# A change to a kernel

A Trainium2 kernel in Tile for eight cores. Each change is traced through the code before it is run; then its result is given, and at the end why.

## The inputs

From the reference program:

~~~python
kernel_name = 'mk_cond_seq_d1_seqx_r2_dfc1d5'
~~~

The reference program's inputs, by name, type and shape, before any split over the cores:

~~~text
x: bfloat16 [64, 128, 1024]
cond_2048: bfloat16 [64, 1024]
L0_cond_W_ada: bfloat16 [2048, 1024]
L0_cond_b_ada: bfloat16 [2048]
L0_cond_Wq: bfloat16 [1024, 1024]
L0_cond_Wkd: bfloat16 [256, 1024]
L0_cond_Wku: bfloat16 [256, 256]
L0_cond_Wvu: bfloat16 [256, 256]
L0_cond_Wo: bfloat16 [1024, 1024]
~~~

## The kernel

This version passes the check below.

~~~python
import numpy as np
import ml_dtypes
import concourse.bass as bass
from concourse import mybir
from concourse.libnrt import PhysicalAddress, get_dma_mask_from_physical, logical_to_physical_core_id
BF = mybir.dt.bfloat16
F32 = mybir.dt.float32
ACT = mybir.ActivationFunctionType
ALU = mybir.AluOpType
AX = mybir.AxisListType.X
GROUPS = [list(range(8))]
NB = 8
U = 2
EPS = 1e-05
def input_shard_spec():
    c8 = ("core_a", "core_b", "hbm")
    return {
        "x": (c8, None, None),
        "L0_cond_W_ada": (c8, None),
        "L0_cond_b_ada": (c8,),
        "L0_cond_Wq": (None, c8),
        "L0_cond_Wo": (c8, None),
    }
def _tables():
    bf = ml_dtypes.bfloat16
    freqs = 1.0 / np.float32(10000.0) ** (np.arange(0, 64, 2, dtype=np.float32) / np.float32(64))
    ang = np.arange(128, dtype=np.float32)[None, :] * freqs[:, None]
    cos = np.tile(np.cos(ang), (4, 1)).astype(bf)
    sin = np.tile(np.sin(ang), (4, 1)).astype(bf)
    neg = np.zeros((128, 4, 128), np.float32)
    for p in range(128):
        if p % 32 < 4:
            neg[p, p % 32, :] = -1.0
    return np.concatenate(
        [np.eye(128, dtype=np.float32).astype(bf), cos, sin, neg.reshape(128, 512).astype(bf)], axis=1
    )
def route(lg, node4):
    me = logical_to_physical_core_id(lg, node4, trn_type="TRN2")
    to = logical_to_physical_core_id(lg - lg % 8, node4, trn_type="TRN2")
    pa = PhysicalAddress.from_phys(to)
    return get_dma_mask_from_physical(me, to), pa.pnc, pa.rid
def kernel(tc, ins, outs):
    nc = tc.nc
    x, cond = ins["x"], ins["cond_2048"]
    w_ada, b_ada = ins["L0_cond_W_ada"], ins["L0_cond_b_ada"]
    wq, wkd = ins["L0_cond_Wq"], ins["L0_cond_Wkd"]
    wku, wvu, wo = ins["L0_cond_Wku"], ins["L0_cond_Wvu"], ins["L0_cond_Wo"]
    out = outs[0]
    tab_d = nc.inline_tensor(_tables())
    with (
        tc.sbuf_pool(name="const", bufs=1) as cp,
        tc.sbuf_pool(name="work", bufs=2) as wp,
        tc.tile_pool(name="psQ", bufs=2, space=bass.MemoryType.PSUM) as psQ,
        tc.tile_pool(name="psO", bufs=2, space=bass.MemoryType.PSUM) as psO,
        tc.tile_pool(name="dram", bufs=1, space=bass.MemoryType.DRAM) as dp,
    ):
        sp_cm = tc.sbuf_pool(name="stage", bufs=1)
        sp = sp_cm.__enter__()
        rank0 = nc.sync.partition_id() == 0
        def qmm(shape, dt=F32):
            return psQ.tile(shape, dt, name="q", tag="q")
        def omm(shape, dt=F32):
            return psO.tile(shape, dt, name="o", tag="o")
        psP_cm = tc.tile_pool(name="psP", bufs=4, space=bass.MemoryType.PSUM)
        psP = psP_cm.__enter__()
        def pmm(shape, dt=F32):
            return psP.tile(shape, dt, name="pp", tag="pp")
        def smm(shape, dt=F32):
            return psS.tile(shape, dt, name="S", tag="S")
        tab = cp.tile([128, 896], BF, name="tab")
        ident_t = cp.tile([128, 128], BF, name="ident")
        ident = ident_t[:]
        negsel = tab[:, 256:768].rearrange("p (j s) -> p j s", j=4)
        ones = cp.tile([128, 64], BF, name="ones")
        epst = cp.tile([128, 1], F32, name="epst")
        cond_s = sp.tile([128, 512], BF, name="cond_s")
        ada_s = sp.tile([128, 2, 1024], BF, name="ada_s")
        b_s = sp.tile([1, 256], BF, name="b_s")
        wq_s = sp.tile([128, 8, 128], BF, name="wq_s")
        wq_mine = [sp.tile([128, n], BF, name=f"wq_mine{i}") for i, n in enumerate((256, 256, 512))]
        wkd_s = sp.tile([128, 2, 1024], BF, name="wkd_s")
        wku_s = sp.tile([128, 2, 256], BF, name="wku_s")
        wvu_s = sp.tile([128, 2, 256], BF, name="wvu_s")
        wo_s = sp.tile([128, 1024], BF, name="wo_s")
        xs = [cp.tile([128, 1024], BF, name=f"x{b}") for b in range(NB)]
        zw = cp.tile([128, 128], BF, name="zw")
        nc.vector.memset(zw[:], 0.0)
        nc.scalar.dma_start(out=ident, in_=tab_d[:, 0:128])
        nc.sync.dma_start(out=cond_s[:], in_=cond[:, :].rearrange("b (h k) -> (b h) k", h=2))
        nc.sync.dma_start(out=ada_s[:, 0], in_=w_ada[0:128, :])
        nc.scalar.dma_start(out=ada_s[:, 1], in_=w_ada[128:256, :])
        nc.scalar.preload_act_table_set("natural_log_exp_and_others")
        nc.sync.dma_start(out=b_s[:], in_=b_ada[:].rearrange("(o k) -> o k", o=1))
        for g in range(4):
            nc.sync.dma_start(
                out=wq_s[32 * g : 32 * g + 32], in_=wq[256 * g : 256 * g + 256, :].rearrange("(b i) k -> i b k", b=8)
            )
        nc.sync.dma_start(out=xs[0][:], in_=x[0, :, :])
        nc.sync.dma_start(out=xs[1][:], in_=x[1, :, :])
        nc.sync.dma_start(out=wkd_s[:, 0], in_=wkd[0:128, :])
        nc.gpsimd.memset(ones[:], 1.0)
        nc.gpsimd.memset(epst[:], EPS)
        mtz = []
        for i in range(2):
            z = cp.tile([128, 128], BF, name=f"mtz{i}")
            nc.gpsimd.memset(z[:], 0.0)
            mtz.append(z)
        man = tc.manual_schedule(engines={mybir.EngineType.PE, mybir.EngineType.DVE, mybir.EngineType.Activation})
        man.__enter__()
        def tp8(dst, src):
            for kc in range(8):
                nc.tensor.transpose(dst[:, kc * 128 : kc * 128 + 128], src[:, kc * 128 : kc * 128 + 128], ident)
        condT = sp.tile([128, 8, 64], BF, name="condT")
        adaT = [sp.tile([128, 8, 128], BF, name=f"adaT{r}") for r in range(2)]
        warm_ps = pmm([128, 512])
        def warm(n):
            for i in range(n):
                nc.tensor.matmul(warm_ps[:, 0:128], lhsT=zw[:], rhs=zw[:], start=True, stop=True)
        warm(24)
        t = pmm([128, 1024], BF)
        for kk in range(4):
            nc.tensor.transpose(t[:, kk * 128 : kk * 128 + 128], cond_s[:, kk * 128 : kk * 128 + 128], ident)
        nc.vector.tensor_copy(
            condT[:].rearrange("p (h k) b -> p k b h", h=2), t[:, 0:512].rearrange("p (k b h) -> p k b h", k=4, h=2)
        )
        pr = pmm([128, 512])
        for r in range(2):
            for hh in range(2):
                t = (pmm if r == 0 else omm)([128, 1024], BF)
                for kk in range(4):
                    kc = hh * 4 + kk
                    nc.tensor.transpose(t[:, kk * 128 : kk * 128 + 128], ada_s[:, r, kc * 128 : kc * 128 + 128], ident)
                dst = adaT[r][:, hh * 4 : hh * 4 + 4, :]
                tv = t[:, 0:512].rearrange("p (k o) -> p k o", k=4)
                if hh == 0:
                    nc.scalar.copy(dst, tv)
                else:
                    nc.vector.tensor_copy(dst, tv)
        for r in range(2):
            o = pr[:, r * 64 : r * 64 + 64]
            for kc in range(8):
                nc.tensor.matmul(o, lhsT=adaT[r][:, kc, :], rhs=condT[:, kc, :], start=(kc == 0), stop=False)
            mm = nc.tensor.matmul(o, lhsT=b_s[:, r * 128 : r * 128 + 128], rhs=ones[0:1, 0:64], start=False, stop=True)
        pdone = mm
        wqt = [pmm([128, 1024], BF), qmm([128, 1024], BF)]
        for blk in range(8):
            nc.tensor.transpose(wqt[blk // 4][:, blk % 4 * 128 : blk % 4 * 128 + 128], wq_s[:, blk, :], ident)
        for i in range(2):
            nc.scalar.copy(wq_mine[i][:], wqt[0][:, i * 256 : i * 256 + 256])
        xhs, hTs, Q, B, lnt = {}, {}, {}, {}, {}
        def bn_half(b, s, end=True):
            if s == 0:
                st = wp.tile([128, 2, 6], F32, name="st", bufs=3)
                mv = wp.tile([128, 2], F32, name="mv", bufs=3)
                rs = wp.tile([128, 1], F32, name="rs", bufs=3)
                lnt[b] = mv, rs, st
            mv, rs, st = lnt[b]
            nc.vector.bn_stats(st[:, s, :], xs[b][:, s * 512 : s * 512 + 512])
            return bn_end(b) if s == 1 and end else None
        def bn_end(b):
            mv, rs, st = lnt[b]
            return nc.vector.bn_aggr(mv[:], st[:])
        def bn(b):
            bn_half(b, 0)
            return bn_half(b, 1)
        def rstd(b):
            mv, rs, _ = lnt[b]
            nc.scalar.activation(rs[:], mv[:, 1:2], ACT.Ln, bias=epst[:])
            nc.scalar.activation(rs[:], rs[:], ACT.Exp, scale=-0.5)
        def xhat(b):
            mv, rs, _ = lnt.pop(b)
            xh = xhs[b] = wp.tile([128, 1024], BF, name="xh", bufs=3)
            nc.vector.tensor_scalar(xh[:], xs[b][:], mv[:, 0:1], rs[:], op0=ALU.subtract, op1=ALU.mult)
        proj = cp.tile([128, 8, 2, 8], F32, name="proj")
        mod = cp.tile([128, 8, 2, 8], F32, name="mod")
        pcopy = nc.vector.tensor_copy(proj[:].rearrange("p s r b -> p r s b"), pr[:, 0:128].rearrange("p (r s b) -> p r s b", r=2, s=8))
        bn_half(0, 0)
        nc.vector.tensor_copy(wq_mine[2][:], wqt[1][:, 0:512])
        gate = bn_half(0, 1)
        modw = mod[:].rearrange("p s r b -> p s (r b)")
        wqT = [cp.tile([128, 8, n, 128], BF, name=f"wqT{i}") for i, n in enumerate((2, 2, 4))]
        wqd = [w[:].rearrange("p r c m -> p r (c m)") for w in wqT]
        with tc.collective(replica_groups=GROUPS, shared_outs=[modw] + wqd, sems=4) as cc:
            inc = cc.remote_dma_broadcast_einops(
                modw, proj[:].rearrange("p s r b -> p s (r b)"), remote_sem=cc.sems[0], rearrange="R P S F -> S P R F"
            )
            incs = [
                cc.remote_dma_broadcast_einops(wqd[h], wq_mine[h][:], remote_sem=cc.sems[1 + h], repeat="R p f -> S p R f")
                for h in range(3)
            ]
            cc.wait_inc(cc.sems[0], inc, acquire=[modw])
            for h in range(3):
                cc.wait_inc(cc.sems[1 + h], incs[h], acquire=[wqd[h]])
        def late_load(out, in_, after):
            ld = nc.sync.dma_start(out=out, in_=in_)
            tc.add_manual_dep(
                ld.ins, after.ins.name,
                mybir.DependencyInfo(mybir.DependencyClass.Sync, mybir.DependencyReason.DATA), reason="exchange first",
            )
        late_load(wkd_s[:, 1], wkd[128:256, :], pdone)
        warm(8)
        rstd(0)
        late_load(wku_s[:], wku[:, :].rearrange("(r p) k -> p r k", p=128), gate)
        late_load(wvu_s[:], wvu[:, :].rearrange("(r p) k -> p r k", p=128), gate)
        late_load(tab[:, 0:768], tab_d[:, 128:896], gate)
        late_load(xs[2][:], x[2, :, :], gate)
        late_load(wo_s[:], wo[:, :], gate)
        for b in range(3, NB):
            late_load(xs[b][:], x[b, :, :], gate)
        wkdT = cp.tile([128, 8, 256], BF, name="wkdT")
        wkuT = cp.tile([128, 2, 2, 4, 32], BF, name="wkuT")
        wvuT = cp.tile([128, 2, 256], BF, name="wvuT")
        woT = cp.tile([128, 8, 8, 128], BF, name="woT")
        modf = mod[:].rearrange("p R r b -> p (R r) b")
        modA = cp.tile([128, 8, 8], F32, name="modA")
        modB = modf[:, 8:16, :]
        def wkd_prep(r):
            t = pmm([128, 1024], BF)[:]
            tp8(t, wkd_s[:, r, :])
            tv = t.rearrange("p (k o) -> p k o", k=8)
            nc.scalar.copy(wkdT[:, :, r * 128 : r * 128 + 128], tv)
        def wkv_prep():
            t = pmm([128, 1024], BF)[:]
            for r in range(2):
                for c in range(2):
                    lo = (c * 2 + r) * 128
                    nc.tensor.transpose(t[:, lo : lo + 128], wku_s[:, r, c * 128 : c * 128 + 128], ident)
                    nc.tensor.transpose(t[:, 512 + lo : 640 + lo], wvu_s[:, r, c * 128 : c * 128 + 128], ident)
            for c in range(2):
                nc.vector.tensor_copy(
                    wkuT[:, c].rearrange("p f g i -> p g f i"),
                    t[:, c * 256 : c * 256 + 256].rearrange("p (g f i) -> p g f i", g=4, f=2),
                )
            nc.vector.tensor_copy(wvuT[:], t[:, 512:1024].rearrange("p (c o) -> p c o", c=2))
        wo_mine = sp.tile([128, 8, 128], BF, name="wo_mine")
        wop = sp.tile([128, 8, 4, 32], BF, name="wop")
        def wo_perm():
            wv = wo_s[:].rearrange("p (g j f i) -> p f j g i", g=4, j=4, f=2)
            for f in range(2):
                nc.gpsimd.tensor_copy(wop[:, f * 4 : f * 4 + 4], wv[:, f])
        def wo_gather():
            t = omm([128, 1024], BF)
            tp8(t, wop[:].rearrange("p c g i -> p (c g i)"))
            nc.scalar.copy(wo_mine[:], t[:].rearrange("p (c n) -> p c n", c=8))
            dst = woT[:].rearrange("p r c n -> p r (c n)")
            with tc.collective(replica_groups=GROUPS, shared_outs=[dst], sems=1) as cc:
                inc = cc.remote_dma_broadcast_einops(
                    dst, wo_mine[:].rearrange("p c n -> p (c n)"), remote_sem=cc.sems[0], repeat="R p f -> S p R f"
                )
                cc.wait_inc(cc.sems[0], inc, acquire=[dst])
        def tr_pe1(b, mk):
            hTs[b] = wp.tile([128, 8, 128], BF, name="hT")
            t = mk([128, 1024], BF)
            tp8(t, xhs[b][:])
            return t
        def tr_mod1(b, t):
            for kc in range(8):
                nc.scalar.activation(
                    hTs[b][:, kc, :], t[:, kc * 128 : kc * 128 + 128], ACT.Identity,
                    scale=modA[:, kc, b : b + 1], bias=modB[:, kc, b : b + 1],
                )
        def tr(b, mk=qmm):
            tr_mod1(b, tr_pe1(b, mk))
        def tr_pe(b, mk, cut=4):
            hTs[b] = wp.tile([128, 8, 128], BF, name="hT")
            ts = [mk([128, 1024], BF), mk([128, 1024], BF)]
            for kc in range(8):
                i, k = (0, kc) if kc < cut else (1, kc - cut)
                nc.tensor.transpose(ts[i][:, k * 128 : k * 128 + 128], xhs[b][:, kc * 128 : kc * 128 + 128], ident)
            return ts
        def tr_mod(b, ts, cut=4):
            for kc in range(8):
                i, k = (0, kc) if kc < cut else (1, kc - cut)
                src, dst = ts[i][:, k * 128 : k * 128 + 128], hTs[b][:, kc, :]
                if i == 0:
                    nc.vector.tensor_scalar(dst, src, modA[:, kc, b : b + 1], modB[:, kc, b : b + 1], op0=ALU.mult, op1=ALU.add)
                else:
                    nc.scalar.activation(dst, src, ACT.Identity, scale=modA[:, kc, b : b + 1], bias=modB[:, kc, b : b + 1])
        def q_mm(b, h, jj):
            alloc(b)
            if jj == 0:
                qps[b, h] = qmm([128, 512])
            w = wqT[jj] if h == 0 else wqT[2][:, :, 2 * jj : 2 * jj + 2]
            for f in range(2):
                c0 = (f * 2 + jj) * 128
                for kc in range(8):
                    nc.tensor.matmul(
                        qps[b, h][:, c0 : c0 + 128], lhsT=w[:, kc, f, :], rhs=hTs[b][:, kc, :], start=(kc == 0), stop=(kc == 7)
                    )
            if jj == 1:
                nc.scalar.copy(Q[b]["q"][:, :, 2 * h : 2 * h + 2, :], qps.pop((b, h))[:].rearrange("p (f j t) -> p f j t", f=2, j=2))
        qps = {}
        def q_j(b, h):
            q_mm(b, h, 0), q_mm(b, h, 1)
        def kd(b):
            alloc(b)
            ps = qmm([128, 512])
            for r in range(2):
                for kc in range(8):
                    nc.tensor.matmul(
                        ps[:, r * 128 : r * 128 + 128], lhsT=wkdT[:, kc, r * 128 : r * 128 + 128],
                        rhs=hTs[b][:, kc, :], start=(kc == 0), stop=(kc == 7),
                    )
            nc.scalar.copy(Q[b]["ckv"][:], ps[:, 0:256].rearrange("p (r t) -> p r t", r=2))
        def alloc(b):
            if b in Q:
                return
            Q[b] = dict(
                q=wp.tile([128, 2, 5, 128], BF, name="q_s", bufs=3),
                ckv=wp.tile([128, 2, 128], BF, name="ckv"),
                v=wp.tile([128, 256], BF, name="v_s", bufs=3),
                c=wp.tile([128, 2, 5, 128], BF, name="cq", bufs=3),
                s=wp.tile([128, 2, 5, 128], BF, name="sq", bufs=3),
                r=wp.tile([128, 2, 5, 128], BF, name="qr", bufs=3),
            )
        def kv(b):
            ckv = Q[b]["ckv"]
            ps = qmm([128, 512])
            for f in range(2):
                for c in range(2):
                    nc.tensor.matmul(
                        ps[:, f * 128 : f * 128 + 128], lhsT=wkuT[:, c, f].rearrange("p g i -> p (g i)"),
                        rhs=ckv[:, c, :], start=(c == 0), stop=(c == 1),
                    )
            for c in range(2):
                nc.tensor.matmul(ps[:, 256:512], lhsT=ckv[:, c, :], rhs=wvuT[:, c, :], start=(c == 0), stop=(c == 1))
            nc.scalar.copy(Q[b]["q"][:, :, 4, :], ps[:, 0:256].rearrange("p (f t) -> p f t", f=2))
            nc.scalar.copy(Q[b]["v"][:], ps[:, 256:512])
        def rope(b, lo, hi):
            q, c, s_, r = (Q[b][k][:, :, lo:hi] for k in "qcsr")
            cosb = tab[:, 0:128].unsqueeze(1).unsqueeze(1).to_broadcast([128, 2, hi - lo, 128])
            sinb = tab[:, 128:256].unsqueeze(1).unsqueeze(1).to_broadcast([128, 2, hi - lo, 128])
            nc.vector.tensor_tensor(c, q, cosb, op=ALU.mult)
            nc.vector.tensor_tensor(s_, q, sinb, op=ALU.mult)
            nc.vector.tensor_tensor(r[:, 0], c[:, 0], s_[:, 1], op=ALU.subtract)
            nc.vector.tensor_tensor(r[:, 1], c[:, 1], s_[:, 0], op=ALU.add)
        def sc(b):
            qr = Q[b]["r"]
            S = smm([128, 4, 4, 128])
            for j in range(4):
                for f in range(2):
                    for g in range(4):
                        p = slice(32 * g, 32 * g + 32)
                        nc.tensor.matmul(
                            S[:, g, j, :], lhsT=qr[p, f, j, :], rhs=qr[p, f, 4, :],
                            start=(f == 0), stop=(f == 1), tile_position=(32 * g, 0),
                        )
            mz = mtz[b % 2]
            nc.vector.reduce_max(mz[:].rearrange("p (g j) -> p g j", g=4)[:, :, 0:4], S[:], axis=AX)
        def mtr(b):
            t = qmm([128, 1024], BF)
            nc.tensor.transpose(t[:, 0:128], mtz[b % 2][:], ident)
            mT = B[b, "m"] = wp.tile([128, 128], BF, name="mT")
            nc.vector.tensor_copy(mT[:], t[:, 0:128])
        def stx(b):
            qr, mT = Q[b]["r"], B[b, "m"]
            ST = smm([128, 4, 4, 128])
            for f in range(2):
                for g in range(4):
                    p = slice(32 * g, 32 * g + 32)
                    nc.tensor.matmul(
                        ST[:, g].rearrange("p j t -> p (j t)"), lhsT=qr[p, f, 4, :],
                        rhs=qr[p, f, 0:4, :].rearrange("p j t -> p (j t)"),
                        start=(f == 0), stop=(f == 1), tile_position=(32 * g, 0),
                    )
            for j in range(4):
                for g in range(4):
                    p = slice(32 * g, 32 * g + 32)
                    nc.tensor.matmul(
                        ST[:, g, j, :], lhsT=negsel[p, j, :], rhs=mT[p, :],
                        start=False, stop=(j == 3), tile_position=(32 * g, 0), skip_group_check=True,
                    )
            P = B[b, "P"] = wp.tile([128, 4, 512], BF, name="P")
            STf = ST[:].rearrange("p g j t -> p g (j t)")
            for cs in (slice(0, 256), slice(256, 512)) if b == NB - 1 else (slice(0, 512),):
                nc.scalar.activation(P[:, :, cs], STf[:, :, cs], ACT.Exp, scale=0.125)
        def pv(b):
            v_s, P = Q[b]["v"], B[b, "P"]
            sums = omm([128, 512])
            for g in range(4):
                nc.tensor.matmul(
                    sums[32 * g : 32 * g + 32, :], lhsT=ones[:, 0:32], rhs=P[:, g, :],
                    start=True, stop=True, tile_position=(0, 32 * g),
                )
            if b == NB - 2:
                Ys = [qmm([128, 512])[:] for _ in range(2)]
            else:
                Y = smm([128, 4, 512])
                Ys = [Y[:, 0], Y[:, 1]]
            for dh in range(2):
                for g in range(4):
                    nc.tensor.matmul(
                        Ys[dh][32 * g : 32 * g + 32, :], lhsT=v_s[:, g * 64 + dh * 32 : g * 64 + dh * 32 + 32],
                        rhs=P[:, g, :], start=True, stop=True, tile_position=(0, 32 * g),
                    )
            lns = wp.tile([128, 512], F32, name="lns")
            nc.scalar.activation(lns[:], sums[:], ACT.Ln)
            nc.scalar.activation(lns[:], lns[:], ACT.Exp, scale=-1.0)
            yT = B[b, "y"] = wp.tile([128, 2, 4, 128], BF, name="yT", bufs=3)
            if b == NB - 2:
                for dh in range(2):
                    nc.vector.tensor_tensor(yT[:, dh].rearrange("p j t -> p (j t)"), Ys[dh], lns[:], op=ALU.mult)
                return
            nc.vector.tensor_tensor(
                yT[:].rearrange("p f j t -> p f (j t)"), Y[:, 0:2, :], lns[:].unsqueeze(1).to_broadcast([128, 2, 512]), op=ALU.mult
            )
        def pv_half(b, h):
            v_s, P = Q[b]["v"], B[b, "P"]
            if h == 0:
                B[b, "y"] = wp.tile([128, 2, 4, 128], BF, name="yT", bufs=3)
                B[b, "l"] = wp.tile([128, 512], F32, name="lns")
                ab, c = qmm([128, 512]), qmm([128, 512])
                sm, y0, y1 = ab[:, 0:256], ab[:, 256:512], c[:, 0:256]
            else:
                Y = smm([128, 4, 512])
                sm, y0, y1 = Y[:, 2, 0:256], Y[:, 0, 0:256], Y[:, 1, 0:256]
            cs = slice(256 * h, 256 * h + 256)
            for dst, lh in ((sm, lambda g: ones[:, 0:32]), (y0, lambda g: v_s[:, g * 64 : g * 64 + 32]), (y1, lambda g: v_s[:, g * 64 + 32 : g * 64 + 64])):
                for g in range(4):
                    nc.tensor.matmul(
                        dst[32 * g : 32 * g + 32, :], lhsT=lh(g), rhs=P[:, g, cs], start=True, stop=True, tile_position=(0, 32 * g)
                    )
            B[b, "h", h] = sm, y0, y1
        def norm_half(b, h):
            sm, y0, y1 = B[b, "h", h]
            cs = slice(256 * h, 256 * h + 256)
            lns = B[b, "l"][:, cs]
            nc.scalar.activation(lns, sm, ACT.Ln)
            nc.scalar.activation(lns, lns, ACT.Exp, scale=-1.0)
            for dh, y in enumerate((y0, y1)):
                nc.vector.tensor_tensor(B[b, "y"][:, dh, 2 * h : 2 * h + 2].rearrange("p j t -> p (j t)"), y, lns, op=ALU.mult)
        ots = {}
        ops = {}
        def o_mm(b, n, lo, hi):
            yT = B[b, "y"]
            if lo == 0:
                ops[b, n] = omm([128, 512])
            for k in range(lo, hi):
                dh, j = k % 2, k // 2
                nc.tensor.matmul(
                    ops[b, n][:], lhsT=yT[:, dh, j, :], rhs=woT[:, 4 * n : 4 * n + 4, dh * 4 + j, :],
                    start=(k == 0), stop=(k == 7),
                )
        def o_fin(b, n):
            if n == 0:
                ots[b] = wp.tile([128, 1024], BF, name="ot", bufs=NB)
            cs = slice(n * 512, n * 512 + 512)
            nc.vector.tensor_tensor(ots[b][:, cs], ops.pop((b, n))[:], xs[b][:, cs], op=ALU.add)
            if b in SPLIT:
                send(b, n * 512, n * 512 + 512)
            elif n == 1:
                send(b, 0, 1024)
        def o(b, n, hook=None):
            o_mm(b, n, 0, 4)
            if hook is not None:
                hook()
            o_mm(b, n, 4, 8)
            o_fin(b, n)
        def o_quarter(b, q, mk):
            if b == NB - 1 and q == 0:
                ots[b] = wp.tile([128, 1024], BF, name="ot", bufs=NB)
            yT, ps = B[b, "y"], mk([128, 512])[:, 0:256]
            def mm(lo, hi):
                for k in range(lo, hi):
                    dh, j = k // 2 % 2, k // 4 * 2 + k % 2
                    nc.tensor.matmul(
                        ps, lhsT=yT[:, dh, j, :], rhs=woT[:, 2 * q : 2 * q + 2, dh * 4 + j, :],
                        start=(k == 0), stop=(k == 7),
                    )
            def fin():
                cs = slice(q * 256, q * 256 + 256)
                nc.vector.tensor_tensor(ots[b][:, cs], ps, xs[b][:, cs], op=ALU.add)
                send_own(b, cs.start, cs.stop)
                send_rest(b, cs.start)
            return mm, fin
        SPLIT = (NB - 4, NB - 3, NB - 2, NB - 1)
        HBM = 4
        recvs = {}
        def recv_make(rp):
            for b in range(NB):
                t = (
                    dp.tile([7, 128, 1024], BF, name=f"recv{b}")[:] if b < HBM
                    else rp.tile([128, 7, 1024], BF, name=f"recv{b}")[:].rearrange("p r d -> r p d")
                )
                cuts = {NB - 1: (0, 256, 512, 768, 1024), NB - 2: (0, 512, 768, 1024)}.get(b, (0, 512, 1024) if b in SPLIT else (0, 1024))
                for lo, hi in zip(cuts, cuts[1:]):
                    recvs[b, lo] = (len(recvs), t[:, :, lo:hi])
        outv = out[:, :, :].rearrange("(r b) t d -> b r t d", b=NB)
        def send_own(b, lo, hi):
            nc.sync.dma_start(out=out[b, :, lo:hi], in_=ots[b][:, lo:hi], cond=rank0, cond_hint=True)
        def send_rest(b, lo):
            k, recv = recvs[b, lo]
            src = ots[b][:, lo : lo + recv.shape[2]]
            full = recv if b < HBM else recv.rearrange("r p d -> p r d")
            for arm in tc.SwitchCoreId([mybir.EngineType.Pool], n=256):
                rank = arm.logical % 8
                if rank == 0:
                    gc.wait_entry_barrier(synchronizes=[full])
                    tot = sum(bin(route(arm.logical + r, arm.node_id_4)[0]).count("1") for r in range(1, 8))
                    gc.wait_inc(gc.sems[k], tot, acquire=[full])
                else:
                    mask, pid, rid = route(arm.logical, arm.node_id_4)
                    done = gc.sems[len(recvs) + (bin(mask).count("1") == 16)] if b in SPLIT else None
                    gc.remote_dma(
                        recv[rank - 1], src, remote_sem=gc.sems[k], local_sem=done, pid=pid, routing_id=rid, dma_engine_mask=mask
                    )
                    if done is not None:
                        last = k == len(recvs) - 1
                        gc.wait_inc(done, bin(mask).count("1"), acquire_for_writing=[src], block_collective=last)
        def send_out(b, lo, hi):
            _, recv = recvs[b, lo]
            if b < HBM:
                nc.sync.dma_start(out=outv[b, 1:8, :, lo:hi], in_=recv, cond=rank0, cond_hint=True)
            else:
                nc.sync.dma_start(
                    out=outv[b, 1:8, :, lo:hi].rearrange("r t d -> t r d"), in_=recv.rearrange("r p d -> p r d"), cond=rank0, cond_hint=True
                )
        def send(b, lo, hi):
            send_own(b, lo, hi), send_rest(b, lo), send_out(b, lo, hi)
        bn_half(1, 0)
        xhat(0)
        wkd_prep(0)
        bn_half(1, 1, end=False)
        warm(5)
        wkd_prep(1)
        t0 = tr_pe(0, omm, 5)
        warm(6)
        nc.vector.tensor_scalar_add(modA[:], modf[:, 0:8, :], 1.0)
        bn_end(1)
        tr_mod(0, t0, 5)
        rstd(1), xhat(1)
        kd(0)
        q_mm(0, 0, 0)
        t1 = tr_pe(1, omm)
        tr_mod(1, t1)
        q_mm(0, 0, 1)
        kd(1)
        wkv_prep()
        psP_cm.__exit__(None, None, None)
        psS_cm = tc.tile_pool(name="psS", bufs=1, space=bass.MemoryType.PSUM)
        psS = psS_cm.__enter__()
        wo_perm()
        rope(0, 0, 2)
        q_j(0, 1)
        bn(2)
        kv(0)
        rstd(2)
        rope(0, 2, 5)
        xhat(2)
        q_j(1, 0)
        wo_gather()
        sp_cm.__exit__(None, None, None)
        rp_cm = tc.sbuf_pool(name="recv", bufs=1)
        recv_make(rp_cm.__enter__())
        gcm = tc.collective(
            replica_groups=GROUPS,
            shared_outs=[r if r.space == bass.MemoryType.DRAM else r.rearrange("r p d -> p r d") for _, r in recvs.values()],
            sems=len(recvs) + 2, alternate_barrier_sems=True,
        )
        gc = gcm.__enter__()
        for b in range(NB):
            last = b == NB - 1
            sc(b)
            if b == 0:
                bn(3)
                kv(1)
                tr(2, mk=omm)
                q_j(1, 1)
                mtr(0)
            elif b == 1:
                o(0, 0)
                o_mm(0, 1, 0, 2)
                mtr(1)
                rope(2, 0, 2)
            elif b < NB - 2:
                tr(b + 2)
                rope(b + 1, 0, 2)
                o_mm(b - 2, 1, 2 if b == 2 else 0, 8)
                o_mm(b - 1, 0, 0, 2)
                mtr(b)
                o_fin(b - 2, 1)
                o_mm(b - 1, 0, 2, 8), o_fin(b - 1, 0)
            elif not last:
                kv(b + 1)
                q_j(b + 1, 0)
                mtr(b)
                rope(b + 1, 0, 2)
                q_mm(b + 1, 1, 0)
            else:
                o(b - 1, 0)
                a, c = o_quarter(b - 1, 2, omm), o_quarter(b - 1, 3, omm)
                a[0](0, 3)
                mtr(b)
            stx(b)
            if b + 3 < NB and b > 0:
                bn(b + 3)
            if b == 0:
                rope(1, 0, 5)
                rstd(3), xhat(3)
                q_j(2, 0)
            elif b == 1:
                q_j(2, 1)
                rope(2, 2, 5)
            elif b < NB - 2:
                q_j(b + 1, 1), kv(b + 1)
                rope(b + 1, 2, 5)
            elif not last:
                q_mm(b + 1, 1, 1)
                rope(b + 1, 2, 5)
                o(b - 1, 0)
            if last:
                a[0](3, 8)
                pv_half(b, 0)
                a[1]()
                norm_half(b, 0)
                c[0](0, 3)
                pv_half(b, 1)
                c[0](3, 8)
                norm_half(b, 1)
                c[1]()
                send_out(b - 1, 512, 768)
                break
            pv(b)
            if b + 3 < NB and b > 0:
                rstd(b + 3), xhat(b + 3)
            if b == 0:
                kd(2)
                tr(3)
                kv(2)
            elif b + 3 < NB:
                kd(b + 2), q_j(b + 2, 0)
            elif b + 2 < NB:
                kd(b + 2), o(b - 1, 1)
            else:
                o(b - 1, 1)
        qs = [o_quarter(NB - 1, q, qmm if q in (1, 2) else omm) for q in range(4)]
        qs[0][0](0, 4), qs[1][0](0, 4)
        qs[0][0](4, 8), qs[0][1]()
        send_out(NB - 2, 768, 1024)
        qs[1][0](4, 8), qs[1][1]()
        qs[2][0](0, 8), qs[2][1]()
        send_out(NB - 1, 0, 256)
        qs[3][0](0, 8), qs[3][1]()
        for q in range(1, 4):
            send_out(NB - 1, q * 256, q * 256 + 256)
        gcm.__exit__(None, None, None)
        rp_cm.__exit__(None, None, None)
        psS_cm.__exit__(None, None, None)
        man.__exit__(None, None, None)
~~~

## The check

Each version is built for the chip and then run in the instruction-level simulator with its race detector on. The run must end, and the outputs must be finite and agree with the reference within bounds. A version can fail by a data race, a semaphore race, a deadlock, NaN or inf, wrong values, a read of memory that it has not written, or a refusal by the build. The simulator fills memory that was never written with NaN and refuses most reads of bytes that still belong to an earlier tile. Tile gives a tile its slot at its first write; tiles of one tag take their slots in the order in which the code first writes them, while other ready work may be reordered; a deadlock over slots is found when the kernel is built. The race detector takes semaphore waits and drains, with what follows from them, as order. Queue order serves between TensorE's matmuls and transposes, except in the row-tile case below; on another engine it does not order a compute instruction's write after an earlier compute instruction's read, whatever the distance. It also counts as data races, when nothing orders them, two engines on one PSUM bank and 32-partition quadrant, reads included; two matmuls from different row tiles of one tiling mode into one bank and quadrant; and two Pool instructions in which different Q7 cores both read or both write the same 16 partitions, the cores being counted from each operand's start partition. A wait on an engine's compute instruction covers its earlier compute instructions. Most reads of SBUF or PSUM bytes last written under another tensor's name are refused, padding included.

## Change 1, to the kernel above

~~~diff
--- before.py
+++ after.py
@@ -50,17 +50,23 @@
     with (
         tc.sbuf_pool(name="const", bufs=1) as cp,
         tc.sbuf_pool(name="work", bufs=2) as wp,
-        tc.tile_pool(name="psQ", bufs=2, space=bass.MemoryType.PSUM) as psQ,
-        tc.tile_pool(name="psO", bufs=2, space=bass.MemoryType.PSUM) as psO,
+        tc.tile_pool(name="psQ", bufs=1, space=bass.MemoryType.PSUM) as psQ,
+        tc.tile_pool(name="psO", bufs=1, space=bass.MemoryType.PSUM) as psO,
         tc.tile_pool(name="dram", bufs=1, space=bass.MemoryType.DRAM) as dp,
     ):
         sp_cm = tc.sbuf_pool(name="stage", bufs=1)
         sp = sp_cm.__enter__()
         rank0 = nc.sync.partition_id() == 0
+        turn, held = dict(q=0, o=0), {}
+        def bank(pool, tag, shape, dt):
+            turn[tag] ^= 1
+            if (tag, turn[tag]) in held.values():
+                turn[tag] ^= 1
+            return pool.tile(shape, dt, name=tag, tag=f"{tag}{turn[tag]}")
         def qmm(shape, dt=F32):
-            return psQ.tile(shape, dt, name="q", tag="q")
+            return bank(psQ, "q", shape, dt)
         def omm(shape, dt=F32):
-            return psO.tile(shape, dt, name="o", tag="o")
+            return bank(psO, "o", shape, dt)
         psP_cm = tc.tile_pool(name="psP", bufs=4, space=bass.MemoryType.PSUM)
         psP = psP_cm.__enter__()
         def pmm(shape, dt=F32):
@@ -280,6 +286,7 @@
             alloc(b)
             if jj == 0:
                 qps[b, h] = qmm([128, 512])
+                held["q", b, h] = "q", turn["q"]
             w = wqT[jj] if h == 0 else wqT[2][:, :, 2 * jj : 2 * jj + 2]
             for f in range(2):
                 c0 = (f * 2 + jj) * 128
@@ -288,6 +295,7 @@
                         qps[b, h][:, c0 : c0 + 128], lhsT=w[:, kc, f, :], rhs=hTs[b][:, kc, :], start=(kc == 0), stop=(kc == 7)
                     )
             if jj == 1:
+                del held["q", b, h]
                 nc.scalar.copy(Q[b]["q"][:, :, 2 * h : 2 * h + 2, :], qps.pop((b, h))[:].rearrange("p (f j t) -> p f j t", f=2, j=2))
         qps = {}
         def q_j(b, h):
@@ -435,6 +443,7 @@
             yT = B[b, "y"]
             if lo == 0:
                 ops[b, n] = omm([128, 512])
+                held["o", b, n] = "o", turn["o"]
             for k in range(lo, hi):
                 dh, j = k % 2, k // 2
                 nc.tensor.matmul(
@@ -445,6 +454,7 @@
             if n == 0:
                 ots[b] = wp.tile([128, 1024], BF, name="ot", bufs=NB)
             cs = slice(n * 512, n * 512 + 512)
+            del held["o", b, n]
             nc.vector.tensor_tensor(ots[b][:, cs], ops.pop((b, n))[:], xs[b][:, cs], op=ALU.add)
             if b in SPLIT:
                 send(b, n * 512, n * 512 + 512)
~~~

### Trace

1. Hunks in order.
 - Pools: psQ and psO go from `bufs=2` to `bufs=1`. `turn` and `held` are added. `bank()` flips `turn[tag]`, flips it back if that bank is held, and makes a tile with tag q0/q1 or o0/o1.
 - `qmm` and `omm` call `bank`; shapes and dtypes are as before.
 - `q_mm`: at `jj == 0` it records the bank in `held`; at `jj == 1` it deletes the record before the ScalarE copy.
 - `o_mm`: at `lo == 0` it records the bank; `o_fin` deletes it before the VectorE add.
 No semaphore, SBUF tile, index or matmul operand changes.

2. PSUM space. Each q or o tile is [128,512] F32 or [128,1024] BF, which is 2048 bytes a partition, one bank. Two tags with one slot make 2 banks for psQ, and likewise 2 for psO. psP holds 4 until it exits, then psS holds one [128,4,4,128] F32 tile of 8192 bytes, 4 banks. The sum is 8 in both phases, equal to the 8 banks the Trainium skill gives.

3. What can go wrong? Earlier, a new tile took whichever of two slots was free. Now its slot is fixed when `bank` runs. PE, DVE and Activation are under `manual_schedule`, so if a new tile's first write stands before the last reader of the earlier tile of its tag, the writer waits for a reader behind it. The question for every tile is therefore whether its tag's previous tile was read out earlier in the code.

4. Python names. `held` keys are ("q", b, h) and ("o", b, n), so they do not clash. `(tag, turn[tag]) in held.values()` compares with tuples stored as `"q", turn["q"]`: the same form. Every `q_mm(...,1)` follows a `q_mm(...,0)` of the same pair. Every `o_fin(b, n)` follows an `o_mm(b, n, 0, ..)`, including (0,1), which starts in trip 1 and ends in trip 2. No `del` meets a missing key. `turn` and `held` are mutated dicts, so no rebinding problem arises in the closures.

5. Tag q before the loop. `turn` starts at 0.
 - wqt[1]: q1, read by `nc.vector.tensor_copy(wq_mine[2][:], wqt[1][:, 0:512])`.
 - kd(0): q0, read at its end.
 - q_mm(0,0,0): q1, held; wqt[1] was read above. `tr_pe(1, omm)` in between takes o tiles only. q_mm(0,0,1) finishes it.
 - kd(1): q0; q_j(0,1): q1; kv(0): q0; q_j(1,0): q1. Each ends with its own ScalarE copy.
 All previous readers stand earlier.

6. Tag q in the loop. Trip 0: kv(1) q0, q_j(1,1) q1, mtr(0) q0, q_j(2,0) q1, kd(2) q0, tr(3) q1, kv(2) q0. Trip 1: mtr q1, q_j(2,1) q0, kd(3) q1, q_j(3,0) q0. Trips 2 to 5 have tr, mtr, q_j, kv, kd in turn, with a further q_j after kd in trips 2 to 4, each helper emitting its readers before returning. Hence no two of these overlap in code order, whichever bank they take.

7. Can two live q tiles land in one tag? There are three places where two or more live at once or a hold is open.
 - Trip 6: `q_mm(b + 1, 1, 0)` holds a bank across `stx(6)`, which takes smm only; `q_mm(b + 1, 1, 1)` ends the hold before pv.
 - pv(6): `Ys = [qmm([128, 512])[:] for _ in range(2)]` with `held` free of q entries, so the flips give two different tags. Their previous tiles, mtr(6)'s and q_j(7,1)'s, were copied out above.
 - pv_half(7,0): `ab, c` likewise take different tags; the previous tiles are mtr(7)'s and a Y of pv(6), all read.
 The double flip would put both on one bank only under a hold, and none is open there.

8. Tag o before the loop and in trips 0 and 1. ada r=1: o1, o0, each copied right after its transposes. tr_pe(0): o1, o0, read by `tr_mod(0, t0, 5)`. tr_pe(1): o1, o0, read by tr_mod(1). wo_gather: o1. tr(2): o0. pv(0) sums: o1. Trip 1: o(0,0) o0, closed by o_fin; o_mm(0,1,0,2) o1, held, previous being the sums of pv(0), read by its Ln. pv(1) sums: flip to o0, free, previous o(0,0) read by o_fin. `turn["o"]` is 0, hold on o1.

9. Trip 2, where the hold matters. o_mm(0,1,2,8) goes on in o1. o_mm(1,0,0,2): flip gives 1, which is held, so it flips back to 0. Previous in o0 is the sums of pv(1), whose Ln stands in trip 1. Both banks are now held. Is another `omm` called before `o_fin(b - 2, 1)`? Only `mtr(b)` stands between, and it uses qmm. o_fin(0,1) then o_fin(1,0) free both. pv(2) sums: o1, previous (0,1), already added.

10. Trips 3 to 6. Trip 3: o_mm(1,1) o0, previous (1,0) done; o_mm(2,0) o1, previous sums(2) done; both finish; sums(3) o0. Trip 4: (2,1) o1, (3,0) o0, sums(4) o1. Trip 5: (3,1) o0, (4,0) o1, sums(5) o0, then o(4,1) o1. Trip 6: o(5,0) o0, sums(6) o1, o(5,1) o0. Every predecessor's reader precedes.

11. Last trip: quarter tiles are not recorded in `held`. Does that let one be overwritten? o(6,0) o1 and closed; a: o0 after o(5,1); c: o1 after o(6,0). `a[1]()` and `c[1]()` come before any further omm. After the break, qs[0] takes o0 and qs[3] takes o1, qs[1] and qs[2] take the two q banks of ab and c. norm_half(7,0) read those in trip 7. Quarters 0 and 1 open together sit in different pools.

12. Does deleting a hold before the reader is emitted matter? `del held[...]` is followed by the copy or add with no `bank` call between, so the reader is still ahead of the next tile.

13. Hazards between banks and accumulation. A tile is still one whole bank with its own `start=True` groups, and Tile places the waits between successive tiles of a slot. The row-tiled matmuls in sc and stx write only smm. Column-tiled ones in pv and pv_half write different quadrants. The Trainium skill says that two engines on one bank and quadrant collide; the successor's write waits on the release of the previous tile, and that covers its readers.

14. Weighing. No fault was found. The riskiest new access is o_mm(1,0,0,2) in trip 2, with (0,1) still open. The line `if (tag, turn[tag]) in held.values():` sends it to o0, already drained by pv(1)'s Ln. What remains is the unseen handling of a pool with several one-slot tags, which the bank total supports. The forecast is a pass.

Verdict before the run: it passes the check (chance of passing: 92 in 100).

### Result

The version passed the check.

## Why change 1 passed

A near version deadlocked:

~~~text
concourse.bass_interp.DeadlockException: Deadlock detected!
Tile o_1125 (needed by I-1126, InstMatmult from kernel.py::444) is waiting for a slot of tag 'o1' of pool 'psO' (bufs=1); all of that tag's slots are held by o_900.
If the tiles on a line above must be live at the same time, raise bufs= for their tag or give some of them another tag.
Core 0, ins I-1127, InstMatmult from kernel.py::444 deadlocked waiting for instruction I-1126, InstMatmult from kernel.py::444 to start in instruction I-1127
Core 0, ins I-1129, InstMatmult from kernel.py::356 deadlocked waiting for instruction I-1127, InstMatmult from kernel.py::444 to start in instruction I-1129
[cut]
~~~

From that version to this one:

~~~diff
--- before.py
+++ after.py
@@ -58,7 +58,9 @@
         sp = sp_cm.__enter__()
         rank0 = nc.sync.partition_id() == 0
-        turn = dict(q=0, o=0)
+        turn, held = dict(q=0, o=0), {}
         def bank(pool, tag, shape, dt):
             turn[tag] ^= 1
+            if (tag, turn[tag]) in held.values():
+                turn[tag] ^= 1
             return pool.tile(shape, dt, name=tag, tag=f"{tag}{turn[tag]}")
         def qmm(shape, dt=F32):
@@ -285,4 +287,5 @@
             if jj == 0:
                 qps[b, h] = qmm([128, 512])
+                held["q", b, h] = "q", turn["q"]
             w = wqT[jj] if h == 0 else wqT[2][:, :, 2 * jj : 2 * jj + 2]
             for f in range(2):
@@ -293,4 +296,5 @@
                     )
             if jj == 1:
+                del held["q", b, h]
                 nc.scalar.copy(Q[b]["q"][:, :, 2 * h : 2 * h + 2, :], qps.pop((b, h))[:].rearrange("p (f j t) -> p f j t", f=2, j=2))
         qps = {}
@@ -440,4 +444,5 @@
             if lo == 0:
                 ops[b, n] = omm([128, 512])
+                held["o", b, n] = "o", turn["o"]
             for k in range(lo, hi):
                 dh, j = k % 2, k // 2
@@ -450,4 +455,5 @@
                 ots[b] = wp.tile([128, 1024], BF, name="ot", bufs=NB)
             cs = slice(n * 512, n * 512 + 512)
+            del held["o", b, n]
             nc.vector.tensor_tensor(ots[b][:, cs], ops.pop((b, n))[:], xs[b][:, cs], op=ALU.add)
             if b in SPLIT:
~~~

The place most likely to break is trip 2. `o_mm(b - 1, 0, 0, 2)` starts tile (1,0) while tile (0,1), begun in trip 1 by `o_mm(0, 1, 0, 2)`, still waits for `o_fin(b - 2, 1)`. Counting o tiles from `turn` = 0, (0,1) takes o1 and the sums of pv(1) take o0.

Plain alternation would then give (1,0) the tag o1. The near version did that. Its message says `o_1125` waits for a slot of tag 'o1' "held by o_900", with bufs=1. The message does not name the calls, but the hunk header `@@ -440,4 +444,5 @@` puts the near version's line 444 at the matmul of `o_mm`. By the count, (1,0) is the only tile that `o_mm` opens while the earlier tile of its tag is unread, so these are (1,0) and (0,1). In manually scheduled code the matmuls of (1,0) stand before the transpose of `mtr(b)` on TensorE, which the message shows waiting behind them (line 356). The add that releases (0,1) stands on VectorE behind the copy of that transpose, so neither could proceed.

Here `held["o", b, n] = "o", turn["o"]` records o1. The test `if (tag, turn[tag]) in held.values():` then flips back to o0, whose last reader, pv(1)'s Ln, stands in trip 1. `del held["o", b, n]` in `o_fin` frees the bank for the sums of pv(2).

The deciding rule comes from the message and the check's text: a one-slot tag admits its next tile after the earlier tile's release. In the kernel before the change, one tag with two slots let (1,0) take the free one.

The trace in hindsight. Step 9 decided it: flip to 1, "which is held, so it flips back to 0". The near version's message agrees, naming o1.

Step 7 miscounts: "There are three places where two or more live at once or a hold is open". At least one more exists: the hold of `q_mm(0, 0, 0)` across `tr_pe(1, omm)`. Step 5 covers it, so nothing changes.

The doubt in step 14, "unseen handling of a pool with several one-slot tags", is settled for build and simulator by the pass; a chip was not run. No step rested on left-out lines.

To carry over. When one tag with two slots is split into two one-slot tags chosen while the code is written out, list the tiles still unread at each new tile, and check that the choice skips their tag, above all for tiles carried from one loop trip into the next.
